# A change to a kernel

A Trainium2 kernel in raw Bass. Each change is traced through the code before it is run; then its result is given, and at the end why.

## The inputs

From the reference program:

~~~python
kernel_name = 'mk_gnn_ffn_d1_gnn_r8_36d904'
_drawn_inputs = setup_inputs
def setup_inputs(seed: int=0):
    np.random.seed(seed)
    _w = jnp.asarray
    def _rec_inputs():
        import jax
        import jax.numpy as jnp
        _gk = jax.random.key(seed)
        x = -0.0002117 + 1 * jax.random.normal(jax.random.fold_in(_gk, 1), (1250, 512), jnp.float32)
        src = jax.random.randint(jax.random.fold_in(_gk, 2), (40000,), 0, 1250, jnp.int32)
        dst = jax.random.randint(jax.random.fold_in(_gk, 3), (40000,), 0, 1250, jnp.int32)
        _o = jnp.argsort(dst, stable=True)
        src = src[_o]
        dst = dst[_o]
        return (x, src, dst)
    x, src, dst = _rec_inputs()
    def _L0_gnn_setup():
        import jax, jax.numpy as jnp
        import numpy as np
        N_NODES = 6250
        N_EDGES = 50000
        IN_DIM = 512
        OUT_DIM = 512
        key = jax.random.key(seed)
        k1, k2, k3, k4 = jax.random.split(key, 4)
        x = jax.random.normal(k1, (N_NODES, IN_DIM), dtype=jnp.float32)
        edge_index = jax.random.randint(k2, (2, N_EDGES), 0, N_NODES, dtype=jnp.int64)
        W = jax.random.normal(k3, (OUT_DIM, IN_DIM), dtype=jnp.float32) / np.sqrt(IN_DIM)
        b = jax.random.normal(k4, (OUT_DIM,), dtype=jnp.float32) * 0.01
        return {'x': x, 'edge_index': edge_index, 'W': W, 'b': b}
    _L0_gnn_all = _L0_gnn_setup()
    _L0_gnn_in = {k: v for k, v in _L0_gnn_all.items() if k in ('W', 'b')}
    del _L0_gnn_all
    def _L0_ffn_setup():
        import jax, jax.numpy as jnp
        import numpy as np
        B, T, D = (4, 1024, 512)
        E, F, CAP = (8, 256, 512)
        key = jax.random.key(seed)
        ks = jax.random.split(key, 6)
        s = 0.02
        return {'x': jax.random.normal(ks[0], (B, T, D), dtype=jnp.float32), 'Wr': jax.random.normal(ks[1], (D, E), dtype=jnp.float32) * s, 'W1': jax.random.normal(ks[2], (E, D, F), dtype=jnp.float32) * s, 'b1': jax.random.normal(ks[3], (E, F), dtype=jnp.float32) * s, 'W2': jax.random.normal(ks[4], (E, F, D), dtype=jnp.float32) * s, 'b2': jax.random.normal(ks[5], (E, D), dtype=jnp.float32) * s}
    _L0_ffn_all = _L0_ffn_setup()
    _L0_ffn_in = {k: v for k, v in _L0_ffn_all.items() if k in ('Wr', 'W1', 'b1', 'W2', 'b2')}
    del _L0_ffn_all
    return {'x': x, 'src': src, 'dst': dst, 'L0_gnn_W': _L0_gnn_in['W'], 'L0_gnn_b': _L0_gnn_in['b'], 'L0_ffn_Wr': _L0_ffn_in['Wr'], 'L0_ffn_W1': _L0_ffn_in['W1'], 'L0_ffn_b1': _L0_ffn_in['b1'], 'L0_ffn_W2': _L0_ffn_in['W2'], 'L0_ffn_b2': _L0_ffn_in['b2']}
def setup_inputs(seed=0):
    import zlib
    import numpy as np
    out = dict(_drawn_inputs(seed))
    spreads = {}
    factors = {'L0_gnn_b': 8.0,
     'L0_ffn_Wr': 8.0,
     'L0_ffn_W1': 8.0,
     'L0_ffn_b1': 52.506,
     'L0_ffn_W2': 8.0,
     'L0_ffn_b2': 64.0}
    for name, (base, spread) in spreads.items():
        noise = np.random.default_rng([zlib.crc32(name.encode()), seed]).standard_normal(out[name].shape)
        drawn = base * np.exp(spread * noise) if base else spread * noise
        out[name] = jnp.asarray(drawn.astype(out[name].dtype))
    for name, factor in factors.items():
        out[name] = (out[name] * factor).astype(out[name].dtype)
    return out
~~~

## The kernel

This version passes the check below. Parts that the changes do not touch are left out, as marked.

~~~python
from contextlib import ExitStack
import numpy as np
import concourse.bass as bass
from concourse import mybir
ALU = mybir.AluOpType
ACT = mybir.ActivationFunctionType
AX = mybir.AxisListType
F32 = mybir.dt.float32
F32R = mybir.dt.float32r
F16 = mybir.dt.float16
I32 = mybir.dt.int32
P = 128
EPS = 1e-5
ROUND = 12582912.0
def gnn_ffn(nc, x, src, dst, gnn_W, gnn_b, Wr, W1, b1, W2, b2, out):
    N, D = x.shape
    E = src.shape[0]
    NX, _, F = W1.shape
    KC = D // P
    FC = F // P
    TP = 125
    T = N // TP
    CAP = min(512, N)
    ROW = E // TP
    WIN = 10
    NW = N // WIN
    HC = 3
    SLOT = HC * P
    NCH = NW * HC
    NB = 5
    WB = NW // NB
    CB = WB * HC
# ... lines 33 to 39 stand in the diff
    SPLIT = [(0, 120), (120, TP)]
    TG = [(0, 4), (4, 8), (8, 10)]
    assert T * TP == N and TP * ROW == E and NX * G16 == P and NW <= P and NB * WB == NW
    with ExitStack() as ctx:
        def sb(name, shape, dt):
            return ctx.enter_context(nc.sbuf_tensor(name, shape, dt))
        def sem(name):
            return ctx.enter_context(nc.semaphore(name))
        ident = sb("ident", [P, P], F32)
        ident16 = sb("ident16", [P, P], F16)
        ones = sb("ones", [P, P], F32)
        ones16 = sb("ones16", [P, P], F16)
        blk = sb("blk", [P, P], F32)
# ... lines 53 to 62 left out
        keyN = sb("keyN", [P, NCH + 1], F16)
        bn = sb("bn", [TP, T, 6], F32)
        mv = sb("mv", [TP, T, 2], F32)
        rstd = sb("rstd", [TP, 3, T], F32)
# ... lines 67 to 69 left out
        degp = sb("degp", [TP, T, NB * 2], F32)
        dis = sb("dis", [TP, 4, T], F32)
        tot = sb("tot", [TP, 2], F32)
        flag = sb("flag", [1, 2], I32)
        bn2 = sb("bn2", [TP, 2, 6], F32)
        mv2 = sb("mv2", [TP, T, 2], F32)
# ... lines 76 to 81 stand in the diff
        wtok = sb("wtok", [TP, T, NX], F32)
        inv_bc = sb("inv_bc", [TP, D], F32)
        onesr = sb("onesr", [1, P], F32R)
        brow = sb("brow", [1, 2, D], F32R)
        base = (nc.sbuf_base + 63) // 64 * 64
        plan = {}
        def at(name, shape, dt, off):
            size = int(np.prod(shape[1:])) * (2 if dt == F16 else 4)
            plan[name] = (off, off + size)
            return nc.alloc_sbuf_tensor_at(name, shape, dt, offset=base + off)
# ... lines 92 to 104 stand in the diff
        grow16 = at("grow16", [TP, ROW], F16, end("grow"))
        gd = at("gd", [NW, SLOT], I32, end("grow16"))
        gs = at("gs", [NW, SLOT], I32, end("gd"))
        ek = at("ek", [NW, 4, SLOT], F32, end("gs"))
        ek16 = at("ek16", [NW, 2, SLOT], F16, end("ek"))
# ... lines 110 to 119 stand in the diff
        iota_n = at("iota_n", [TP, N], F32, end("srcq_f"))
# ... lines 121 to 126 stand in the diff
        xn2 = at("xn2", [TP, 2, D], F32, end("XTl"))
        WrN = at("WrN", [P, KC, NX], F32, end("xn2"))
        Wrh = at("Wrh", [P, KC, NX, G16], F32R, end("WrN"))
        Wrl = at("Wrl", [P, KC, NX, G16], F32R, end("Wrh"))
        LG = at("LG", [P, N], F32, end("Wrl"))
# ... lines 132 to 135 left out
        W1h, W1l, W2h, W2l = [], [], [], []
        for n, off in enumerate((plan["HB"][0], plan["OHN"][0])):
            W1h.append(at(f"W1h{n}", [P, KC, F], F32R, off))
            W1l.append(at(f"W1l{n}", [P, KC, F], F32R, end(f"W1h{n}")))
# ... lines 140 to 151 stand in the diff
        TR = banks[0:2]
        psX = ctx.enter_context(nc.psum_tensor("psX", [P, 3, 512], F32))
        psY = ctx.enter_context(nc.psum_tensor("psY", [P, 2, 512], F32))
# ... lines 155 to 160 stand in the diff
        s_x = [sem(f"s_x{i}") for i in range(5)]
        s_W = sem("s_W")
# ... lines 163 to 169 left out
        s_grow = sem("s_grow")
        s_start = sem("s_start")
        s_gath = sem("s_gath")
        s_ek = sem("s_ek")
        s_kps = sem("s_kps")
# ... lines 175 to 181 left out
        s_std = sem("s_std")
        s_nmr = sem("s_nmr")
# ... lines 184 to 187 left out
        s_bc = sem("s_bc")
        s_bcv = sem("s_bcv")
# ... lines 190 to 192 left out
        s_blk = sem("s_blk")
        s_m = sem("s_m")
# ... lines 195 to 200 stand in the diff
        s_gend = sem("s_gend")
        s_tot = sem("s_tot")
# ... lines 203 to 215 left out
        s_res = sem("s_res")
# ... lines 217 to 231 left out
        s_lg = sem("s_lg")
        s_max = sem("s_max")
        s_exp = sem("s_exp")
        s_ind = sem("s_ind")
        s_m16 = sem("s_m16")
# ... lines 237 to 245 left out
        s_w1l = sem("s_w1l")
        s_w2l = sem("s_w2l")
        s_mm1 = sem("s_mm1")
        s_gelu = sem("s_gelu")
        s_hh = sem("s_hh")
        s_hl = sem("s_hl")
        s_mm2 = sem("s_mm2")
# ... lines 253 to 259 stand in the diff
        dst_v = dst.rearrange("(r c) -> r c", c=ROW)
        src_v = src.rearrange("(r c) -> r c", c=ROW)
        block = ctx.enter_context(nc.Block())
        @block.sync
        def _(sp):
# ... lines 265 to 270 stand in the diff
                sp.dma_start(src_e[a:b, :], src_v[a:b, :]).then_inc(s_src, 16)
            sp.dma_start(b1row[:], b1.rearrange("e (f p) -> (e f) p", p=P)).then_inc(s_b1, 16)
            sp.wait_ge(s_counts, 1)
            for i in range(5):
                for a, b in SPLIT:
                    sp.dma_start(X1[a:b, 2 * i:2 * i + 2, :], x_v[a:b, 2 * i:2 * i + 2, :]).then_inc(s_x1[i], 16)
                if i == 0:
                    sp.dma_start(WrN[:], Wr.rearrange("(c p) e -> p c e", p=P)).then_inc(s_Wr, 16)
            for e in range(NX):
                if e >= 2:
                    sp.wait_ge(s_w1l, e - 1)
# ... lines 282 to 297 left out
        def _(pool):
# ... lines 299 to 316 left out
            pool.memset(blk[:], 1.0).then_inc(s_blk, 1)
# ... lines 318 to 321 left out
            pool.affine_select(out=blk_v, in_=blk_v, compare_op=ALU.is_ge, fill=0.0, base=0,
                               pattern=[[-G16, NX], [0, G16]], channel_multiplier=1).then_inc(s_blk, 1)
# ... lines 324 to 329 stand in the diff
                pool.iota(iota_n[:], pattern=[[1, N]], base=0, channel_multiplier=0,
                          allow_small_or_imprecise_dtypes=True).then_inc(s_giota, 1)
            pool.wait_ge(s_counts, 1)
            pool.memset(b2z[:], 0.0).then_inc(s_b2z, 1)
            def low(to, full, high, done):
                pool.tensor_tensor(to, full, high.bitcast(F32), ALU.subtract).then_inc(done, 1)
            def low_w1(e):
                if e >= 2:
                    pool.wait_ge(s_mm1, NP * (e - 1))
# ... lines 339 to 361 left out
        def _(act):
# ... lines 363 to 365 left out
            for c in range(KC):
                if c:
                    act.wait_ge(s_ssq, c)
                act.activation(Wsq[:], Wn[:, c, :], ACT.Square, accum_out=wsc[:, 0, c:c + 1]).then_inc(s_ssq, 1)
            act.wait_ge(s_ssq, KC)
# ... lines 371 to 379 stand in the diff
                act.wait_ge(s_tr, c + 1)
                act.activation(WTh[:, c, :], TR[c % 2][:], ACT.Copy).then_inc(s_hi, 1)
            def high_x(t):
# ... lines 383 to 385 left out
                act.activation(XNh[:, t % 2, :, :].rearrange("p a c -> p (a c)"), TR[t % 2][:, 0:KC * TP],
                               ACT.Copy).then_inc(s_hi, 1)
# ... lines 388 to 404 stand in the diff
            for b in range(NB):
                for k, (g0, g1) in enumerate(SETS):
# ... lines 407 to 413 stand in the diff
            act.wait_ge(s_counts, 1)
            act.activation(dis[:, 2, :], dis[:, 1, :], ACT.Sqrt).then_inc(s_droot, 1)
            act.wait_ge(s_dis, 1)
            for t in range(T):
                act.activation(HDh[:, t, :], HB[:, t, :], ACT.Copy, scale=dis[:, 3, t:t + 1]).then_inc(s_hdh, 1)
            def high_w1(e):
                if e >= 2:
                    act.wait_ge(s_mm1, NP * (e - 1))
# ... lines 422 to 432 left out
            def root2(t):
                act.wait_ge(s_var2, t + 1)
                act.activation(rs2[:, 1, t:t + 1], rs2[:, 0, t:t + 1], ACT.Sqrt).then_inc(s_std2, 1)
# ... lines 436 to 441 left out
            def high_x2(t):
                act.wait_ge(s_tr2, t + 1)
# ... lines 444 to 461 stand in the diff
            act.wait_ge(s_b1c, 1)
            for e in range(NX):
                for i, (f, a, b) in enumerate(PIECES):
                    n = e * NP + i
                    act.wait_ge(s_mm1, n + 1)
# ... lines 467 to 470 left out
                    act.activation(HG[:, i % 2, 0:b - a], psX[:, i % 3, 0:b - a], ACT.Gelu,
                                   bias=b1col[:, e * FC + f:e * FC + f + 1]).then_inc(s_gelu, 1)
# ... lines 473 to 479 left out
        def _(dve):
            chain = [0]
            def link(ins):
                chain[0] += 1
                ins.then_inc(s_link, 1)
                dve.wait_ge(s_link, chain[0])
# ... lines 486 to 488 left out
            dve.tensor_scalar(diag16[:], ident16[0:TP, 0:TP], dst_e[:, 0:1], None, ALU.mult).then_inc(s_diag, 1)
            def stats(t):
                dve.wait_ge(s_x[t // 2], 32)
# ... lines 492 to 501 stand in the diff
                                         ALU.mult).then_inc(s_nmr, 1)
            dve.wait_ge(s_rowps, 1)
            dve.wait_ge(s_const, 3)
            link(dve.tensor_scalar(cmp16[0:TP, 0:TP], psS[0:TP, 0:TP], win0[0:TP, :], None, ALU.is_lt, ALU.add,
                                   accum_out=sm[0:TP, 0:1]))
            link(dve.tensor_scalar(sm[0:TP, 1:2], sm[0:TP, 0:1], -1.0, 0.0, ALU.add, ALU.max))
# ... lines 508 to 513 stand in the diff
                                   accum_out=sm[0:TP, 2:3]))
            link(dve.scalar_tensor_tensor(sm[0:TP, 3:4], sm[0:TP, 1:2], float(ROW), sm[0:TP, 2:3], ALU.mult, ALU.add))
            link(dve.tensor_scalar(sm[0:TP, 4:5], sm[0:TP, 3:4], float(E - SLOT), None, ALU.min))
            dve.tensor_copy(smi[0:NW, 1:2], sm[0:NW, 4:5]).then_inc(s_start, 1)
# ... lines 518 to 525 left out
            for c in range(KC):
                dve.tensor_scalar(Wn[:, c, :], Wn[:, c, :], wsc[:, 6, c:c + 1], None, ALU.mult).then_inc(s_wscale, 1)
            for c in range(KC):
# ... lines 529 to 537 stand in the diff
            link(dve.tensor_scalar(ek[:, 1, :], gs[:], 1.0 / TP, 0.5 / TP - 0.5, ALU.mult, ALU.add))
            link(dve.tensor_scalar(ek[:, 2, :], ek[:, 1, :], ROUND, -ROUND, ALU.add, ALU.add))
# ... lines 540 to 546 stand in the diff
            def low_x(t):
                dve.wait_ge(s_hi, KC + t + 1)
# ... lines 549 to 593 stand in the diff
            general = dve.value_load(flag[0:1, 0:1], min_val=0, max_val=1)
# ... lines 595 to 600 stand in the diff
                with dve.Fori(0, T) as q:
                    dve.wait_ge(s_gsrc, q + 1)
                    dve.wait_ge(s_gmm, q * (5 * ROW // 2) + 1)
                    dve.tensor_scalar(srcq_f[:], src_f[:], iota_n[:, bass.ds(q * TP, 1)], None,
                                      ALU.subtract).then_inc(s_gsrc, 1)
                    dve.wait_ge(s_gsrc, q + 2)
                    dve.tensor_copy(junk[:, 0:1], win0[:])
                    with dve.Fori(0, 5) as d:
                        with dve.Fori(0, ROW // 2) as c:
                            step = (q * 5 + d) * (ROW // 2) + c
                            dve.wait_ge(s_gmm, step + 1)
                            for k in range(2):
                                dve.tensor_scalar(ohs[:, k, 0:TP], iota_n[:, 0:TP], srcq_f[:, bass.ds(c * 2 + k, 1)],
                                                  None, ALU.is_equal)
                                last = dve.tensor_scalar(ohd[:, k, :], iota_n[:, bass.ds(d * DC, DC)],
# ... lines 616 to 627 left out
                for t in range(T):
                    own = AT2[0:TP, t, t * TP:(t + 1) * TP]
# ... lines 630 to 653 left out
            def low_x2(t):
                dve.wait_ge(s_hi2, t + 1)
                to = XTl[:, :, t * TP:(t + 1) * TP]
                dve.tensor_tensor(to, TR[t % 2][:, 0:KC * TP].rearrange("p (c n) -> p c n", c=KC),
                                  XTh[:, :, t * TP:(t + 1) * TP].bitcast(F32), ALU.subtract).then_inc(s_lo2, 1)
            for t in range(T):
# ... lines 660 to 664 left out
                dve.scalar_tensor_tensor(tmp, H[t % 2][0:TP, :], 0.0, inv_bc[:], ALU.max, ALU.mult).then_inc(s_res, 1)
                dve.wait_ge(s_res, t + 1)
                link(dve.scalar_tensor_tensor(X1[:, t, :], tmp, dis[:, 3, t:t + 1], X1[:, t, :], ALU.mult, ALU.add))
# ... lines 668 to 687 stand in the diff
            link(dve.tensor_scalar(lows[:, 0, 1:2], sel[:, 5:6], 1.0 / G16, None, ALU.mult))
            for r in range(ROUNDS):
# ... lines 690 to 703 stand in the diff
            dve.wait_ge(s_exp, 1)
            link(dve.tensor_tensor_scan(LG[:], CL[:], CL[:], 0.0, ALU.bypass, ALU.add))
            link(dve.scalar_tensor_tensor(LG[:], LG[:], sel[:, 8:9], CL[:], ALU.is_le, ALU.mult))
            link(dve.tensor_tensor(LG[:], LG[:], GE[:], ALU.add))
            link(dve.reciprocal(sel[:, 9:10], sel[:, 2:3]))
            dve.scalar_tensor_tensor(EX[:], EX[:], sel[:, 9:10], LG[:], ALU.mult, ALU.mult).then_inc(s_w, 1)
# ... lines 710 to 719 left out
            for e in range(NX):
                for t in range(T):
# ... lines 722 to 725 left out
                    dve.scalar_tensor_tensor(X1[:, t, :], O4[n % 4][0:TP, :], wtok[:, t, e:e + 1], X1[:, t, :],
                                             ALU.mult, ALU.add).then_inc(s_acc, 1)
        @block.tensor
        def _(pe):
            pe.wait_ge(s_diag, 1)
            pe.wait_ge(s_const, 1)
            pe.matmul(psS[0:TP, 0:TP], ones16[0:TP, 0:TP], diag16[:], start=True, stop=True).then_inc(s_rowps, 1)
            pe.wait_ge(s_gb, 16)
            pe.wait_ge(s_ident, 2)
# ... lines 735 to 740 stand in the diff
                    pe.wait_ge(s_wscale, o + 1)
                    last = pe.transpose(TR[c % 2][:, o * P:(o + 1) * P], Wn[:, o, c * P:(c + 1) * P], ident[:])
                last.then_inc(s_tr, 1)
            pe.wait_ge(s_wscale, KC + 1)
            pe.wait_ge(s_const, 3)
            for k in range(2):
                for c in range(KC):
                    last = pe.matmul(H[k][0:TP, c * P:(c + 1) * P], ones[:, 0:TP], dscale[:, k, c, :], start=True, stop=True)
            last.then_inc(s_bc, 1)
            def turn(t):
                pe.wait_ge(s_xn, t + 1)
                pe.wait_ge(s_lo, KC + t - 1)
                for c in range(KC):
                    last = pe.transpose(TR[t % 2][:, c * TP:(c + 1) * TP], HB[:, t, c * P:(c + 1) * P],
                                        ident[0:TP, 0:TP])
                last.then_inc(s_tr, 1)
            def project(t):
                pe.wait_ge(s_lo, KC + t + 1)
                if t < 2:
                    pe.wait_ge(s_bcv, 2)
                else:
                    pe.wait_ge(s_hb, t - 1)
                for n, (a, w) in enumerate(((XNh, WTh), (XNl, WTh), (XNh, WTl))):
                    for c in range(KC):
                        last = pe.matmul(H[t % 2][0:TP, :], a[:, t % 2, c, :], w[:, c, :],
                                         start=(n == 0 and c == 0), stop=False)
                for k in range(2):
                    last = pe.matmul(H[t % 2][0:TP, :], onesr[:, 0:TP], brow[:, k, :], start=False, stop=(k == 1))
# ... lines 769 to 780 stand in the diff
                    turn(t + 2)
            pe.wait_ge(s_m, TP)
# ... lines 783 to 789 stand in the diff
                    for g in range(g0, g1):
# ... lines 791 to 798 stand in the diff
            pe.wait_ge(s_flag, 1)
            general = pe.value_load(flag[0:1, 0:1], min_val=0, max_val=1)
            with pe.If(general):
                DC = N // 5
                pe.matmul(psS[0:1, 0:1], tot[:, 0:1], ones[0:TP, 0:1], start=True, stop=True).then_inc(s_gmm, 1)
                with pe.Fori(0, T) as q:
                    with pe.Fori(0, 5) as d:
# ... lines 806 to 812 left out
                        with pe.Fori(1, ROW // 2) as c:
                            pe.wait_ge(s_goh, group * (ROW // 2) + c + 1)
                            pe.matmul(psS[0:TP, 0:DC], ohs[:, 0, 0:TP], ohd[:, 0, :], start=False, stop=False,
                                      skip_group_check=True)
# ... lines 817 to 822 stand in the diff
                if t >= 2:
                    pe.wait_ge(s_res, t - 1)
                cols = slice(t * TP, (t + 1) * TP)
                for q in range(T):
                    for n, part in enumerate((HDh, HDl)):
                        if t == 0:
                            pe.wait_ge((s_hdh, s_hdl)[n], q + 1)
                        if q == T - 1 and n == 1:
                            with pe.If(general):
                                for q2 in range(T):
                                    for part2 in (HDh, HDl):
                                        pe.matmul(H[t % 2][0:TP, :], AT2[0:TP, q2, cols], part2[:, q2, :], start=False,
                                                  stop=False, skip_group_check=True)
                        last = pe.matmul(H[t % 2][0:TP, :], AT[0:TP, q, cols], part[:, q, :],
                                         start=(q == 0 and n == 0), stop=(q == T - 1 and n == 1))
                last.then_inc(s_agg, 1)
            def turn2(t):
                pe.wait_ge(s_xn2, t + 1)
                if t >= 2:
                    pe.wait_ge(s_lo2, t - 1)
                for c in range(KC):
                    last = pe.transpose(TR[t % 2][:, c * TP:(c + 1) * TP], xn2[:, t % 2, c * P:(c + 1) * P],
                                        ident[0:TP, 0:TP])
                last.then_inc(s_tr2, 1)
            def logits(g):
# ... lines 848 to 886 stand in the diff
                for t in range(T):
                    n = e * T + t
                    if n >= 4:
                        pe.wait_ge(s_acc, n - 3)
                    for k, (z, w) in enumerate(((Hh, W2h), (Hl, W2h), (Hh, W2l))):
                        for f in range(FC):
                            last = pe.matmul(O4[n % 4][0:TP, :], z[:, e % 2, f, t * TP:(t + 1) * TP],
# ... lines 894 to 901 stand in the diff
                    last = pe.transpose(O4[g][0:TP, (t - t0) * P:(t - t0 + 1) * P], EX[:, t * TP:(t + 1) * TP], ident[:])
                last.then_inc(s_wT, 1)
            pe.wait_ge(s_b2, 16)
            pe.wait_ge(s_wtok, 3)
            for t in range(T):
                if t >= 4:
                    pe.wait_ge(s_b2a, t - 3)
                pe.matmul(O4[t % 4][0:TP, :], EX[:, t * TP:(t + 1) * TP], b2z[:], start=True, stop=True).then_inc(s_b2p, 1)
            pe.wait_ge(s_b2a, T)
# ... lines 911 to 917 stand in the diff
    from concourse.bass_utils import run_bass_kernel_spmd as _run
# ... lines 919 to 927 left out
~~~

## The check

Each version is built for the chip and then run in the instruction-level simulator with its race detector on. The run must end, and the outputs must be finite and agree with the reference within bounds. A version can fail by a data race, a semaphore race, a deadlock, NaN or inf, wrong values, a read of memory that it has not written, or a refusal by the build. The simulator fills memory that was never written with NaN and refuses most reads of bytes that still belong to an earlier tile. The race detector takes semaphore waits and drains, with what follows from them, as order. Queue order serves between TensorE's matmuls and transposes, except in the row-tile case below; on another engine it does not order a compute instruction's write after an earlier compute instruction's read, whatever the distance. It also counts as data races, when nothing orders them, two engines on one PSUM bank and 32-partition quadrant, reads included; two matmuls from different row tiles of one tiling mode into one bank and quadrant; and two Pool instructions in which different Q7 cores both read or both write the same 16 partitions, the cores being counted from each operand's start partition. A wait on an engine's compute instruction covers its earlier compute instructions. Most reads of SBUF or PSUM bytes last written under another tensor's name are refused, padding included.

## Change 1, to the kernel above

~~~diff
--- before.py
+++ after.py
@@ -33,7 +33,10 @@
     GW = 5
     KEYS = WIN + 2
     NK = T * WIN
+    QA = 5
     SETS = [(0, 3), (3, 5)]
+    NROOM = 272
+    NPARTS = [(0, 2 * CB), (2 * CB, NROOM), (NROOM, NCH)]
     HSCALE = 16384.0
     G16 = 16
     ROUNDS = 7
@@ -76,6 +79,7 @@
         rs2 = sb("rs2", [TP, 4, T], F32)
         b1row = sb("b1row", [NX * FC, P], F32)
         b1col = sb("b1col", [P, NX * FC], F32)
+        mx = sb("mx", [P, 8], F32)
         sel = sb("sel", [P, 16], F32)
         cnt = sb("cnt", [P, ROUNDS, 4], F32)
         lows = sb("lows", [P, ROUNDS + 1, 2], F32)
@@ -92,13 +96,15 @@
         def end(name):
             return (plan[name][1] + 63) // 64 * 64
         AT = at("AT", [P, T, N + 6], F16, 0)
-        HB = at("HB", [TP, T, D], F32, end("AT"))
-        XNh = at("XNh", [P, 2, KC, TP], F32R, end("HB"))
+        XNh = at("XNh", [P, 2, KC, TP], F32R, 0)
         XNl = at("XNl", [P, 2, KC, TP], F32R, end("XNh"))
         WTh = at("WTh", [P, KC, D], F32R, end("XNl"))
         WTl = at("WTl", [P, KC, D], F32R, end("WTh"))
-        OHM = at("OHM", [P, P, NCH], F16, end("WTl"))
-        OHN = at("OHN", [P, 2, NK, CB], F16, end("OHM"))
+        assert end("WTl") <= end("AT")
+        HB = at("HB", [TP, T, D], F32, end("AT"))
+        OHM = at("OHM", [P, P, NCH], F16, end("HB"))
+        OHN = at("OHN", [P, NK, NROOM], F16, end("OHM"))
+        room = nc.sbuf_usable_end - base
         Wn = at("Wn", [P, KC, D], F32, plan["OHN"][0])
         Wsq = at("Wsq", [P, D], F32, end("Wn"))
         grow = at("grow", [TP, ROW], I32, end("Wsq"))
@@ -110,10 +116,9 @@
         dscale = at("dscale", [P, 2, KC, P], F32, end("ek16"))
         cmp16 = at("cmp16", [TP, ROW], F16, end("dscale"))
         assert end("cmp16") <= end("OHN")
-        HDh = at("HDh", [TP, T, D], F16, plan["XNh"][0])
+        HDh = at("HDh", [TP, T, D], F16, plan["OHN"][0])
         HDl = at("HDl", [TP, T, D], F16, end("HDh"))
-        assert end("HDl") <= plan["OHM"][0]
-        AT2 = at("AT2", [P, T, N + 6], F16, plan["OHN"][0])
+        AT2 = at("AT2", [P, T, N + 6], F16, end("HDl"))
         dst_f = at("dst_f", [TP, ROW], F32, plan["OHM"][0])
         src_f = at("src_f", [TP, ROW], F32, end("dst_f"))
         srcq_f = at("srcq_f", [TP, ROW], F32, end("src_f"))
@@ -121,6 +126,7 @@
         ohs = at("ohs", [TP, 2, P], F16, end("iota_n"))
         ohd = at("ohd", [TP, 2, N // 5], F16, end("ohs"))
         atp = at("atp", [TP, N // 5], F32, end("ohd"))
+        assert end("AT2") <= room
         X1 = at("X1", [TP, T, D], F32, plan["OHM"][0])
         XTh = at("XTh", [P, KC, N], F32R, end("X1"))
         XTl = at("XTl", [P, KC, N], F32R, end("XTh"))
@@ -140,12 +146,12 @@
             W2h.append(at(f"W2h{n}", [P, FC, D], F32R, end(f"W1l{n}")))
             W2l.append(at(f"W2l{n}", [P, FC, D], F32R, end(f"W2h{n}")))
         Hh = at("Hh", [P, 2, FC, N], F32R, 0)
-        Hl = at("Hl", [P, 2, FC, N], F32R, plan["XNh"][0])
         HG = at("HG", [P, 2, 512], F32, end("W2l0"))
-        assert end("Hh") <= plan["HB"][0] and end("Hl") <= plan["OHM"][0] and end("HG") <= plan["XNh"][0]
-        EX = at("EX", [P, N], F32, end("W2l1"))
+        assert end("Hh") <= plan["HB"][0] and end("HG") <= plan["OHM"][0]
+        Hl = at("Hl", [P, 2, FC, N], F32R, end("W2l1"))
+        EX = at("EX", [P, N], F32, end("Hl"))
         GE = at("GE", [P, N], F32, end("EX"))
-        assert end("GE") <= end("OHN"), (end("GE"), end("OHN"))
+        assert end("GE") <= room
         CL = at("CL", [P, N], F32, end("Hh"))
         assert end("CL") <= plan["HB"][0]
         banks = [ctx.enter_context(nc.psum_tensor(f"bank{i}", [P, 512], F32)) for i in range(3)]
@@ -155,6 +161,7 @@
         H = [banks[2], psY[:, 0, :]]
         O4 = [banks[0], banks[1], banks[2], psY[:, 0, :]]
         psS = psY[:, 1, :]
+        LP = [psX[:, 2, :], psY[:, 0, :], banks[2]]
         psS16 = psS.bitcast(F16)
         AB = [psX, psY]
         s_dst = sem("s_dst")
@@ -195,6 +202,8 @@
         s_n = sem("s_n")
         s_set = sem("s_set")
         s_at = sem("s_at")
+        s_at2 = sem("s_at2")
+        s_own = sem("s_own")
         s_src = sem("s_src")
         s_gsrc = sem("s_gsrc")
         s_gp = sem("s_gp")
@@ -253,7 +262,8 @@
         s_acc = sem("s_acc")
         s_out = sem("s_out")
         sets = len(SETS)
-        PIECES = [(f, a, b) for f in range(FC) for a, b in ((0, 500), (500, 1000), (1000, N))]
+        PIECES = [(f, a, b) for a, b in ((0, 500), (500, 1000), (1000, N)) for f in range(FC)]
+        TURNS = {2: {7: 0}, 3: {9: 1}, 4: {}, 5: {4: 2}, 6: {7: 3}, 7: {9: 4}, 8: {11: 5}, 10: {6: 6}}
         NP = len(PIECES)
         x_v = x.rearrange("(t p) d -> p t d", p=TP)
         out_v = out.rearrange("(t p) d -> p t d", p=TP)
@@ -265,6 +275,8 @@
             for a, b in SPLIT:
                 sp.dma_start(dst_e[a:b, :], dst_v[a:b, :]).then_inc(s_dst, 16)
             for i in range(5):
+                if i == 1:
+                    sp.wait_ge(s_grow, 16)
                 for a, b in SPLIT:
                     sp.dma_start(HB[a:b, 2 * i:2 * i + 2, :], x_v[a:b, 2 * i:2 * i + 2, :]).then_inc(s_x[i], 16)
             for a, b in SPLIT:
@@ -324,6 +336,13 @@
             pool.wait_ge(s_blk, 3)
             pool.affine_select(out=blk_v, in_=blk_v, compare_op=ALU.is_ge, fill=0.0, base=G16 - 1,
                                pattern=[[G16, NX], [0, G16]], channel_multiplier=-1).then_inc(s_blk, 1)
+            for b in range(NB):
+                pool.wait_ge(s_at, 2 * b + 2)
+                if b == NB - 1:
+                    pool.wait_ge(s_at2, 1)
+                for t in (2 * b, 2 * b + 1):
+                    own = AT[0:TP, t, t * TP:(t + 1) * TP]
+                    pool.tensor_tensor(own, own, ident16[0:TP, 0:TP], ALU.add).then_inc(s_own, 1)
             pool.wait_ge(s_flag, 1)
             general = pool.value_load(flag[0:1, 0:1], min_val=0, max_val=1)
             with pool.If(general):
@@ -371,9 +390,9 @@
             act.activation(wsc[:, 1, :], wsc[:, 0, :], ACT.Sqrt, scale=float(D)).then_inc(s_wroot, 1)
             def root(g):
                 act.wait_ge(s_var, g + 1)
-                act.activation(rstd[:, 1, 5 * g:5 * g + 5], rstd[:, 0, 5 * g:5 * g + 5], ACT.Sqrt).then_inc(s_std, 1)
+                act.activation(rstd[:, 1, 2 * g:2 * g + 2], rstd[:, 0, 2 * g:2 * g + 2], ACT.Sqrt).then_inc(s_std, 1)
             def norm(t):
-                act.wait_ge(s_nmr, t // 5 + 1)
+                act.wait_ge(s_nmr, t // 2 + 1)
                 act.activation(HB[:, t, :], HB[:, t, :], ACT.Identity, bias=nmr[:, t:t + 1],
                                scale=rstd[:, 2, t:t + 1]).then_inc(s_xn, 1)
             def high_w(c):
@@ -388,17 +407,18 @@
             def hidden(t):
                 act.wait_ge(s_h, t + 1)
                 act.activation(HB[:, t, :], H[t % 2][0:TP, :], ACT.Copy).then_inc(s_hb, 1)
-            root(0)
+            for g in range(3):
+                root(g)
             for c in range(KC):
                 high_w(c)
-            for t in range(3):
-                norm(t)
+            norm(0)
+            norm(1)
             for t in range(T):
                 high_x(t)
-                if t == 1:
-                    root(1)
-                if t + 3 < T:
-                    norm(t + 3)
+                if t + 2 < T:
+                    norm(t + 2)
+                if t < 2:
+                    root(t + 3)
                 if t >= 1:
                     hidden(t - 1)
             hidden(T - 1)
@@ -407,7 +427,7 @@
                     act.wait_ge(s_set, 2 * b + k + 1)
                     ps = AB[k][0:TP, :, 0:GW * NK].rearrange("p g (w q d) -> p q g w d", q=T, d=WIN)
                     d0 = (b * 5 + g0) * GW * WIN
-                    for q in range(T):
+                    for q in range(T if b < NB - 1 else QA):
                         to = AT[0:TP, q, d0:d0 + (g1 - g0) * GW * WIN].rearrange("p (g w d) -> p g w d", w=GW, d=WIN)
                         last = act.activation(to, ps[:, q], ACT.Copy, accum_out=degp[:, q, 2 * b + k:2 * b + k + 1])
                     last.then_inc(s_at, 1)
@@ -444,18 +464,19 @@
                 act.activation(XTh[:, :, t * TP:(t + 1) * TP],
                                TR[t % 2][:, 0:KC * TP].rearrange("p (c n) -> p c n", c=KC), ACT.Copy).then_inc(s_hi2, 1)
             for t in range(T):
+                if t >= 2:
+                    high_x2(t - 2)
                 root2(t)
                 norm2(t)
                 if t == 4:
                     high_w1(0)
                 if t == 5:
                     high_w2(0)
-                if t >= 1:
-                    high_x2(t - 1)
+            high_x2(T - 2)
             high_x2(T - 1)
             for g, (t0, t1) in enumerate(TG):
                 act.wait_ge(s_lgp, g + 1)
-                act.activation(LG[:, t0 * TP:t1 * TP], psX[:, g, 0:(t1 - t0) * TP], ACT.Copy).then_inc(s_lg, 1)
+                act.activation(LG[:, t0 * TP:t1 * TP], LP[g][:, 0:(t1 - t0) * TP], ACT.Copy).then_inc(s_lg, 1)
             act.wait_ge(s_max, 1)
             act.activation(EX[:], LG[:], ACT.Exp, bias=sel[:, 1:2], accum_out=sel[:, 2:3]).then_inc(s_exp, 1)
             high_w1(1)
@@ -492,10 +513,10 @@
                 link(dve.bn_stats(bn[:, t, :], HB[:, t, :]))
                 link(dve.bn_aggr(mv[:, t, :], bn[:, t, :]))
             def variances(g):
-                a, b = 5 * g, 5 * g + 5
+                a, b = 2 * g, 2 * g + 2
                 dve.tensor_scalar(rstd[:, 0, a:b], mv[:, a:b, 1], EPS, None, ALU.add).then_inc(s_var, 1)
             def scales(g):
-                a, b = 5 * g, 5 * g + 5
+                a, b = 2 * g, 2 * g + 2
                 dve.wait_ge(s_std, g + 1)
                 link(dve.reciprocal(rstd[:, 2, a:b], rstd[:, 1, a:b]))
                 dve.scalar_tensor_tensor(nmr[:, a:b], mv[:, a:b, 0], -1.0, rstd[:, 2, a:b], ALU.mult,
@@ -508,6 +529,7 @@
             dve.tensor_copy(smi[0:TP, 0:1], sm[0:TP, 1:2]).then_inc(s_rr, 1)
             for t in range(2):
                 stats(t)
+            variances(0)
             dve.wait_ge(s_grow, 16)
             link(dve.tensor_copy(grow16[:], grow[:]))
             link(dve.tensor_scalar(cmp16[:], grow16[:], win0[0:TP, :], None, ALU.is_lt, ALU.add,
@@ -529,9 +551,13 @@
                 dve.tensor_scalar(dscale[:, 0, c, :], ident[:], wsc[:, 7, c:c + 1], None, ALU.mult)
                 last = dve.tensor_scalar(dscale[:, 1, c, :], ident[:], wsc[:, 5, c:c + 1], None, ALU.mult)
             last.then_inc(s_wscale, 1)
-            for t in range(2, 5):
-                stats(t)
-            variances(0)
+            def pair(g):
+                stats(2 * g)
+                stats(2 * g + 1)
+                variances(g)
+            pair(1)
+            scales(0)
+            pair(2)
             dve.wait_ge(s_gath, 32)
             link(dve.tensor_scalar(ek[:, 0, :], gd[:], win0[0:NW, :], None, ALU.subtract))
             link(dve.tensor_scalar(ek[:, 0, :], ek[:, 0, :], -1.0, float(WIN), ALU.max, ALU.min))
@@ -540,7 +566,6 @@
             dve.scalar_tensor_tensor(ek16[:, 0, :], ek[:, 2, :], -float(TP), gs[:], ALU.mult, ALU.add).then_inc(s_ek, 1)
             dve.scalar_tensor_tensor(ek16[:, 1, :], ek[:, 2, :], float(KEYS), ek[:, 0, :], ALU.mult,
                                      ALU.add).then_inc(s_ek, 1)
-            scales(0)
             def low_w(c):
                 dve.wait_ge(s_hi, c + 1)
                 dve.tensor_tensor(WTl[:, c, :], TR[c % 2][:], WTh[:, c, :].bitcast(F32), ALU.subtract).then_inc(s_lo, 1)
@@ -549,45 +574,56 @@
                 dve.tensor_tensor(XNl[:, t % 2, :, :].rearrange("p a c -> p (a c)"), TR[t % 2][:, 0:KC * TP],
                                   XNh[:, t % 2, :, :].rearrange("p a c -> p (a c)").bitcast(F32),
                                   ALU.subtract).then_inc(s_lo, 1)
-            for c in range(KC):
-                low_w(c)
-            dve.wait_ge(s_bc, 1)
-            dve.tensor_copy(onesr[:], ones[0:1, :])
-            link(dve.tensor_copy(brow[:, 0, :], H[0][0:1, :]))
-            dve.tensor_tensor(brow[:, 1, :], H[0][0:1, :], brow[:, 0, :].bitcast(F32), ALU.subtract).then_inc(s_bcv, 1)
-            dve.tensor_copy(inv_bc[:], H[1][0:TP, :]).then_inc(s_bcv, 1)
-            for t in range(5, T):
-                stats(t)
-            variances(1)
-            low_x(0)
+            def bias_row():
+                dve.wait_ge(s_bc, 1)
+                dve.tensor_copy(onesr[:], ones[0:1, :])
+                link(dve.tensor_copy(brow[:, 0, :], H[0][0:1, :]))
+                dve.tensor_tensor(brow[:, 1, :], H[0][0:1, :], brow[:, 0, :].bitcast(F32),
+                                  ALU.subtract).then_inc(s_bcv, 1)
+                dve.tensor_copy(inv_bc[:], H[1][0:TP, :]).then_inc(s_bcv, 1)
+            low_w(0)
+            low_w(1)
             dve.wait_ge(s_kps, 1)
             for k, to in ((0, keyM), (1, keyN)):
                 last = dve.tensor_copy(to[:, 0:NCH].rearrange("p (w h) -> p h w", h=HC),
                                        psS16[:, k * HC * (NW + 1):(k + 1) * HC * (NW + 1)].rearrange(
                                            "p (h w) -> p h w", h=HC)[:, :, 0:NW])
             link(last)
-            scales(1)
-            done = 1
+            between = {1: (low_w, 2), 4: (low_w, 3), 7: (low_x, 0), 8: (scales, 1), 9: (bias_row,), 12: (pair, 3),
+                       18: (low_x, 1), 20: (scales, 2), 26: (pair, 4), 30: (scales, 3), 36: (low_x, 2), 40: (scales, 4),
+                       54: (low_x, 3), 71: (low_x, 4), 88: (low_x, 5), 105: (low_x, 6), 122: (low_x, 7),
+                       TP + 26: (low_x, 8), TP + 53: (low_x, 9)}
+            def aside(j):
+                if j in between:
+                    step, *which = between[j]
+                    step(*which)
             for j in range(TP):
                 dve.tensor_scalar(OHM[:, j, :], keyM[:, 0:NCH], float(j), None, ALU.is_equal).then_inc(s_m, 1)
-                if j % 12 == 11 and done < T:
-                    low_x(done)
-                    done += 1
-            for b in range(NB):
-                if b >= 2:
-                    dve.wait_ge(s_set, 2 * b - 2)
+                aside(j)
+            for n0, n1 in NPARTS:
+                if n0 == NROOM:
+                    dve.wait_ge(s_set, 4)
                 for n in range(NK):
                     key = float(n // WIN * KEYS + n % WIN)
-                    last = dve.tensor_scalar(OHN[:, b % 2, n, :], keyN[:, b * CB:(b + 1) * CB], key, None, ALU.is_equal)
+                    last = dve.tensor_scalar(OHN[:, n, n0 % NROOM:(n1 - 1) % NROOM + 1], keyN[:, n0:n1], key, None,
+                                             ALU.is_equal)
+                    if n0 == 0:
+                        aside(TP + n)
                 last.then_inc(s_n, 1)
+            for k, (g0, g1) in enumerate(SETS):
+                dve.wait_ge(s_set, 2 * NB - 1 + k)
+                ps = AB[k][0:TP, :, 0:GW * NK].rearrange("p g (w q d) -> p q g w d", q=T, d=WIN)
+                d0 = ((NB - 1) * 5 + g0) * GW * WIN
+                for q in range(QA, T):
+                    to = AT[0:TP, q, d0:d0 + (g1 - g0) * GW * WIN].rearrange("p (g w d) -> p g w d", w=GW, d=WIN)
+                    last = dve.tensor_scalar(to, ps[:, q], 1.0, None, ALU.mult, ALU.add,
+                                             accum_out=degp[:, q, 2 * NB - 2 + k:2 * NB - 1 + k])
+            last.then_inc(s_at2, 1)
+            dve.wait_ge(s_at2, 1)
             dve.wait_ge(s_at, 2 * NB)
             link(dve.tensor_reduce(dis[:, 0, :], degp[:], AX.X, ALU.add))
             dve.tensor_reduce(tot[:, 0:1], dis[:, 0, :], AX.X, ALU.add).then_inc(s_tot, 1)
             link(dve.tensor_scalar(dis[:, 1, :], dis[:, 0, :], 1.0, None, ALU.add))
-            for t in range(T):
-                own = AT[0:TP, t, t * TP:(t + 1) * TP]
-                last = dve.tensor_tensor(own, own, ident16[0:TP, 0:TP], ALU.add)
-            link(last)
             dve.wait_ge(s_totps, 1)
             dve.tensor_scalar(flag[:, 0:1], psS[0:1, 0:1], float(E), None, ALU.not_equal).then_inc(s_flag, 1)
             dve.wait_ge(s_flag, 1)
@@ -595,6 +631,7 @@
             with dve.If(general):
                 dve.wait_ge(s_src, 32)
                 dve.wait_ge(s_giota, 1)
+                dve.wait_ge(s_own, T)
                 dve.tensor_copy(dst_f[:], dst_e[:]).then_inc(s_gev, 1)
                 dve.tensor_copy(src_f[:], src_e[:]).then_inc(s_gsrc, 1)
                 DC = N // 5
@@ -668,20 +705,26 @@
                 link(dve.bn_stats(bn2[:, t % 2, :], X1[:, t, :]))
                 link(dve.bn_aggr(mv2[:, t, :], bn2[:, t % 2, :]))
                 dve.tensor_scalar(rs2[:, 0, t:t + 1], mv2[:, t, 1:2], EPS, None, ALU.add).then_inc(s_var2, 1)
+                if t >= 2:
+                    low_x2(t - 2)
                 dve.wait_ge(s_std2, t + 1)
                 link(dve.reciprocal(rs2[:, 2, t:t + 1], rs2[:, 1, t:t + 1]))
                 dve.scalar_tensor_tensor(rs2[:, 3, t:t + 1], mv2[:, t, 0:1], -1.0, rs2[:, 2, t:t + 1], ALU.mult,
                                          ALU.mult).then_inc(s_nmr2, 1)
-                if t >= 1:
-                    low_x2(t - 1)
+            low_x2(T - 2)
             low_x2(T - 1)
             dve.wait_ge(s_b1T, 1)
             dve.tensor_copy(b1col[:], psS[:, 256:256 + NX * FC]).then_inc(s_b1c, 1)
-            dve.wait_ge(s_lg, len(TG))
-            dve.tensor_reduce(sel[:, 0:1], LG[:], AX.X, ALU.max)
-            link(dve.tensor_reduce(lows[:, 0, 0:1], LG[:], AX.X, ALU.min))
+            for g, (t0, t1) in enumerate(TG):
+                dve.wait_ge(s_lg, g + 1)
+                cols = LG[:, t0 * TP:t1 * TP]
+                dve.tensor_reduce(mx[:, g:g + 1], cols, AX.X, ALU.max)
+                last = dve.tensor_reduce(mx[:, 4 + g:5 + g], cols, AX.X, ALU.min)
+            link(last)
+            dve.tensor_reduce(sel[:, 0:1], mx[:, 0:len(TG)], AX.X, ALU.max)
+            link(dve.tensor_reduce(lows[:, 0, 0:1], mx[:, 4:4 + len(TG)], AX.X, ALU.min))
             dve.tensor_scalar(sel[:, 1:2], sel[:, 0:1], -1.0, None, ALU.mult).then_inc(s_max, 1)
-            link(dve.tensor_tensor(sel[:, 3:4], sel[:, 0:1], lows[:, 0, 0:1], ALU.subtract))
+            dve.tensor_tensor(sel[:, 3:4], sel[:, 0:1], lows[:, 0, 0:1], ALU.subtract)
             link(dve.scalar_tensor_tensor(sel[:, 4:5], lows[:, 0, 0:1], -1.0, sel[:, 0:1], ALU.mult, ALU.max))
             link(dve.tensor_scalar(sel[:, 4:5], sel[:, 4:5], 1e-6, 1e-30, ALU.mult, ALU.add))
             link(dve.scalar_tensor_tensor(sel[:, 5:6], sel[:, 3:4], 1.001, sel[:, 4:5], ALU.mult, ALU.add))
@@ -690,14 +733,16 @@
                 link(dve.scalar_tensor_tensor(cnt[:, r, 0:1], jcol[:, 0:1], lows[:, r, 1:2], lows[:, r, 0:1], ALU.mult,
                                               ALU.add))
                 link(dve.tensor_scalar(GE[:], LG[:], cnt[:, r, 0:1], None, ALU.is_ge, ALU.add, accum_out=cnt[:, r, 1:2]))
-                dve.tensor_scalar(cnt[:, r, 2:3], cnt[:, r, 1:2], float(CAP), None, ALU.is_ge).then_inc(s_ind, 1)
+                dve.tensor_scalar(cnt[:, r, 2:3], cnt[:, r, 1:2], float(CAP), -1.0 / G16, ALU.is_ge,
+                                  ALU.add).then_inc(s_ind, 1)
+                link(dve.tensor_scalar(lows[:, r + 1, 1:2], lows[:, r, 1:2], 1.0 / G16, None, ALU.mult))
                 dve.wait_ge(s_m16, r + 1)
-                link(dve.tensor_scalar(cnt[:, r, 3:4], psS[:, 300 + r:301 + r], -1.0, None, ALU.add))
-                link(dve.tensor_scalar(lows[:, r + 1, 1:2], lows[:, r, 1:2], 1.0 / G16, None, ALU.mult))
-                link(dve.scalar_tensor_tensor(lows[:, r + 1, 0:1], cnt[:, r, 3:4], lows[:, r, 1:2], lows[:, r, 0:1],
-                                              ALU.mult, ALU.add))
+                link(dve.scalar_tensor_tensor(lows[:, r + 1, 0:1], psS[:, 300 + r:301 + r], lows[:, r, 1:2],
+                                              lows[:, r, 0:1], ALU.mult, ALU.add))
             low_t, step = lows[:, ROUNDS, 0:1], lows[:, ROUNDS - 1, 1:2]
-            link(dve.scalar_tensor_tensor(sel[:, 6:7], step, 2.0, low_t, ALU.mult, ALU.add))
+            link(dve.scalar_tensor_tensor(sel[:, 10:11], low_t, -1.0, low_t, ALU.mult, ALU.max))
+            link(dve.scalar_tensor_tensor(sel[:, 11:12], sel[:, 10:11], 1.2e-7, low_t, ALU.mult, ALU.add))
+            link(dve.scalar_tensor_tensor(sel[:, 6:7], step, 2.0, sel[:, 11:12], ALU.mult, ALU.add))
             link(dve.tensor_scalar(GE[:], LG[:], sel[:, 6:7], None, ALU.is_ge, ALU.add, accum_out=sel[:, 7:8]))
             link(dve.scalar_tensor_tensor(CL[:], LG[:], low_t, GE[:], ALU.is_ge, ALU.subtract))
             link(dve.tensor_scalar(sel[:, 8:9], sel[:, 7:8], -1.0, float(CAP), ALU.mult, ALU.add))
@@ -735,6 +780,14 @@
             pe.wait_ge(s_rr, 1)
             pe.transpose(psS[:, 256:256 + KC], gb4[:], ident[0:KC, 0:KC]).then_inc(s_gbT, 1)
             for c in range(KC):
+                if c == 2:
+                    pe.wait_ge(s_ek, 2)
+                    for k in range(2):
+                        for h in range(HC):
+                            to = (k * HC + h) * (NW + 1)
+                            last = pe.transpose(psS16[:, to:to + NW], ek16[:, k, h * P:(h + 1) * P],
+                                                ident16[0:NW, 0:NW])
+                    last.then_inc(s_kps, 1)
                 if c >= 2:
                     pe.wait_ge(s_lo, c - 1)
                 for o in range(KC):
@@ -769,12 +822,6 @@
                 last.then_inc(s_h, 1)
             turn(0)
             turn(1)
-            pe.wait_ge(s_ek, 2)
-            for k in range(2):
-                for h in range(HC):
-                    to = (k * HC + h) * (NW + 1)
-                    last = pe.transpose(psS16[:, to:to + NW], ek16[:, k, h * P:(h + 1) * P], ident16[0:NW, 0:NW])
-            last.then_inc(s_kps, 1)
             for t in range(T):
                 project(t)
                 if t + 2 < T:
@@ -783,7 +830,7 @@
             pe.wait_ge(s_pad, 1)
             pe.wait_ge(s_hb, T)
             for b in range(NB):
-                pe.wait_ge(s_n, b + 1)
+                pe.wait_ge(s_n, sum(n0 < (b + 1) * CB for n0, _ in NPARTS[:2]))
                 for k, (g0, g1) in enumerate(SETS):
                     if b:
                         pe.wait_ge(s_at, 2 * b - 1 + k)
@@ -791,8 +838,10 @@
                         for w in range(GW):
                             for h in range(HC):
                                 i = (g * GW + w) * HC + h
+                                if b * CB + i == NROOM:
+                                    pe.wait_ge(s_n, len(NPARTS))
                                 last = pe.matmul(AB[k][:, g - g0, w * NK:(w + 1) * NK], OHM[:, :, b * CB + i],
-                                                 OHN[:, b % 2, :, i], start=(h == 0), stop=(h == HC - 1))
+                                                 OHN[:, :, (b * CB + i) % NROOM], start=(h == 0), stop=(h == HC - 1))
                     last.then_inc(s_set, 1)
             pe.wait_ge(s_tot, 1)
             pe.matmul(psS[0:1, 0:1], tot[:, 0:1], ones[0:TP, 0:1], start=True, stop=True).then_inc(s_totps, 1)
@@ -817,6 +866,7 @@
                             pe.matmul(psS[0:TP, 0:DC], ohs[:, 1, 0:TP], ohd[:, 1, :], start=False, stop=False,
                                       skip_group_check=True).then_inc(s_gmm, 1)
             pe.wait_ge(s_counts, 1)
+            pe.wait_ge(s_own, T)
             pe.wait_ge(s_b1, 16)
             pe.transpose(psS[:, 256:256 + NX * FC], b1row[:], ident[0:NX * FC, 0:NX * FC]).then_inc(s_b1T, 1)
             def aggregate(t):
@@ -848,39 +898,47 @@
                 t0, t1 = TG[g]
                 pe.wait_ge(s_lo2, t1)
                 pe.wait_ge(s_wrs, 1)
+                if g:
+                    pe.wait_ge(s_res, T)
                 cols = slice(t0 * TP, t1 * TP)
                 for n, (w, a) in enumerate(((Wrh, XTh), (Wrl, XTh), (Wrh, XTl))):
                     for c in range(KC):
-                        last = pe.matmul(psX[:, g, 0:(t1 - t0) * TP], w[:, c, :, :].rearrange("p e j -> p (e j)"),
+                        last = pe.matmul(LP[g][:, 0:(t1 - t0) * TP], w[:, c, :, :].rearrange("p e j -> p (e j)"),
                                          a[:, c, cols], start=(n == 0 and c == 0), stop=(n == 2 and c == KC - 1))
                 last.then_inc(s_lgp, 1)
-            aggregate(0)
-            for t in range(1, T):
+            def hidden_piece(e, i, rounds=()):
+                f, a, b = PIECES[i]
+                n = e * NP + i
+                if n == 0:
+                    pe.wait_ge(s_w1l, 1)
+                elif n == 2:
+                    pe.wait_ge(s_lg, 1)
+                elif n >= 3:
+                    pe.wait_ge(s_gelu, n - 2)
+                for k, (w, z) in enumerate(((W1h, XTh), (W1l, XTh), (W1h, XTl))):
+                    for c in range(KC):
+                        last = pe.matmul(psX[:, i % 3, 0:b - a], w[e % 2][:, c, f * P:(f + 1) * P],
+                                         z[:, c, a:b], start=(k == 0 and c == 0), stop=(k == 2 and c == KC - 1))
+                        if (k * KC + c) in rounds:
+                            r = rounds[k * KC + c]
+                            pe.wait_ge(s_ind, r + 1)
+                            pe.matmul(psS[:, 300 + r:301 + r], blk[:], cnt[:, r, 2:3], start=True, stop=True
+                                      ).then_inc(s_m16, 1)
+                last.then_inc(s_mm1, 1)
+            def hidden_layer(e):
+                pe.wait_ge(s_w1l, e + 1)
+                for i in range(NP):
+                    hidden_piece(e, i)
+            for t in range(T):
                 aggregate(t)
-                turn2(t - 1)
-                if t == 6:
-                    logits(0)
+                if t >= 2:
+                    turn2(t - 2)
+            logits(0)
+            turn2(T - 2)
+            hidden_piece(0, 0)
             turn2(T - 1)
             logits(1)
             logits(2)
-            def hidden_layer(e, rounds):
-                pe.wait_ge(s_w1l, e + 1)
-                for i, (f, a, b) in enumerate(PIECES):
-                    n = e * NP + i
-                    if n >= 3:
-                        pe.wait_ge(s_gelu, n - 2)
-                    elif n == 0:
-                        pe.wait_ge(s_lg, len(TG))
-                    for k, (w, z) in enumerate(((W1h, XTh), (W1l, XTh), (W1h, XTl))):
-                        for c in range(KC):
-                            last = pe.matmul(psX[:, i % 3, 0:b - a], w[e % 2][:, c, f * P:(f + 1) * P],
-                                             z[:, c, a:b], start=(k == 0 and c == 0), stop=(k == 2 and c == KC - 1))
-                    last.then_inc(s_mm1, 1)
-                    if i < len(rounds):
-                        r = rounds[i]
-                        pe.wait_ge(s_ind, r + 1)
-                        pe.matmul(psS[:, 300 + r:301 + r], blk[:], cnt[:, r, 2:3], start=True, stop=True
-                                  ).then_inc(s_m16, 1)
             def output_layer(e):
                 pe.wait_ge(s_w2l, e + 1)
                 pe.wait_ge(s_hl, NP * (e + 1))
@@ -894,8 +952,10 @@
                                              w[e % 2][:, f, :], start=(k == 0 and f == 0), stop=(k == 2 and f == FC - 1))
                     last.then_inc(s_mm2, 1)
             pe.wait_ge(s_blk, 4)
-            hidden_layer(0, range(0, 4))
-            hidden_layer(1, range(4, ROUNDS))
+            for n in range(1, 2 * NP):
+                if n == NP:
+                    pe.wait_ge(s_w1l, 2)
+                hidden_piece(n // NP, n % NP, TURNS.get(n, {}))
             pe.wait_ge(s_w, 1)
             for g, (t0, t1) in enumerate(TG):
                 for t in range(t0, t1):
@@ -911,7 +971,7 @@
             for e in range(NX):
                 output_layer(e)
                 if e + 2 < NX:
-                    hidden_layer(e + 2, ())
+                    hidden_layer(e + 2)
 _INS = ['x', 'src', 'dst', 'L0_gnn_W', 'L0_gnn_b', 'L0_ffn_Wr', 'L0_ffn_W1', 'L0_ffn_b1', 'L0_ffn_W2', 'L0_ffn_b2']
 def kernel(**inputs):
     import concourse.bacc as _bacc
~~~

### Trace

1. Hunks in order.
 - Constants `QA`, `NROOM`, `NPARTS`; new tensor `mx`.
 - `XNh/XNl/WTh/WTl` move onto `AT`; `HB`, `OHM` and a single `OHN` ring of 272 slots follow. `HDh/HDl` move onto `OHN`, with `AT2` behind them; `Hl`, `EX`, `GE` follow `W2l1`.
 - `LP` banks for the logits; new semaphores `s_at2`, `s_own`; `PIECES` reordered; `TURNS` added.
 - SP waits `s_grow` before the x loads with i>=1.
 - Pool takes over the identity add on `AT`.
 - ACT: norms in pairs; only `q < QA` in the last `AT` batch; logits read from `LP`.
 - DVE: pairs, the `between` table, `OHN` in three parts, the last batch's `q >= QA`, `low_x2` later, max/min per group, shorter search rounds.
 - PE: key transposes earlier, `OHN` ring, `logits`, `hidden_piece`.

2. Space. N=1250, T=10, NW=125, NCH=375, CB=75, NK=100.
 - `AT` is 10*1256*2=25120 bytes, so it ends at 25152 when rounded up. `XNh` ends at 4032, `XNl` at 8064, `WTh` at 16256 and `WTl` at 24448, so that assert holds.
 - `HB` ends at 45632, `OHM` (96000) at 141632, and `OHN` (100*272*2=54400) at 196032.
 - The old layout was 25152+20480+24448+96000+30000, about 196080, so the total does not grow.
 - `AT2`: 141632+20480+25120=187232. `GE`: 141632+16384+20000+5000+5000 with rounding is about 188.1K. Both lie below 196032.
 - `HG` ends at 41536+4096=45632, equal to `OHM`'s start. The prints fit.

3. `AT` over the weights: can ACT overwrite `WTh` while PE reads it? The first `AT` write follows `hidden(T - 1)`, which waits `s_h` 10. That is raised by the last matmul of `project(9)`, which had waited `s_lo` 14. The readers and the `low_*` writers are therefore finished.

4. `OHN` ring. Part 0 fills slots 0..149, part 1 fills 150..271, and part 2 (keys 272..374) fills slots 0..102 after `dve.wait_ge(s_set, 4)`.
 - `s_set` 4 means batches 0 and 1 (columns 0..149) have finished, so the slots are free.
 - PE waits `s_n` 1 for b=0 and b=1. It waits 2 for b=2, whose columns are 150..224. In b=3 (225..299) it waits 3 exactly at 272.
 - Part 2 needs only `s_set` 4, so no cycle forms.

5. The `between` table: does DVE wait on something it issues later?
 - `low_x(0)` at j=7 needs `high_x(0)`, which needs `turn(0)` and `norm(0)`; `scales(0)` came earlier.
 - `project(0)` needs `s_bcv` 2 from j=9.
 - ACT then does `norm(2)` (`scales(1)`, j=8) and `root(3)` (`pair(3)`, j=12) before `high_x(1)`, which j=18 wants.
 - `root(4)` needs `pair(4)` at j=26, before `low_x(2)` at j=36.
 - `scales(3)` at j=30 and `scales(4)` at j=40 find their roots issued.
 - `low_x(9)` falls at TP+53, inside part 0. No cycle appears.

6. Key transposes at c==2: DVE runs `low_w(0)`, `low_w(1)` and then waits `s_kps` 1. PE needs only `s_ek` 2 there, set before `low_w`. The c=3 transposes need `s_lo` 2, also already issued. The `gbT` consumers between are left out, so nothing is inferred from them.

7. Pool's identity add.
 - For b it waits `s_at` 2b+2; tiles 2b and 2b+1 occupy columns 250b..250b+249, exactly batch b.
 - For b=4, rows q=8 and 9 are DVE's, hence `pool.wait_ge(s_at2, 1)`.
 - Operands are SBUF only, legal on Pool. Each core works in its own partitions.
 - PE waits `s_own` T before `aggregate`, so that read is ordered.

8. The last `AT` batch, b=4, is now split between two engines.
 - ACT keeps `act.wait_ge(s_set, 2 * b + k + 1)`, which is 9 for k=0 and 10 for k=1. It reads `ps[:, q]` for `q in range(QA)`, that is 0..4.
 - DVE does `dve.wait_ge(s_set, 2 * NB - 1 + k)`, also 9 and 10, and reads `ps[:, q]` for 5..9.
 - `AB[0]` is `psX`, [P, 3, 512] fp32, one 2 KiB bank per g. The view is `"p g (w q d) -> p q g w d"`, and every q slice spans all three g banks on partitions 0..124, hence all four quadrants.

9. Does any line order those reads?
 - The `AT` and `degp` destinations are disjoint: q 0..4 against q 5..9. The SBUF side is clean.
 - For PSUM, at `s_set` 9 ACT's q=0 touches `psX` banks 0, 1 and 2, and DVE's q=5 touches the same three. At 10 the pair repeats on `psY` banks 0 and 1.
 - DVE's `dve.wait_ge(s_at, 2 * NB)` stands after its ten reads. ACT has no wait on `s_at2` between them.
 - DVE's earlier `dve.wait_ge(s_set, 4)` covers PE and, through PE's `s_at` waits, ACT's batch 0, and PE's `s_at` waits stop at 8 (b=4,k=1: `2*4-1+1`), which covers ACT only through batch 3. Batch 4 stays unordered.
 - The Trainium skill's PSUM page says ScalarE reading alongside VectorE on one bank and quadrant collides even at disjoint columns, and that colliding readers mostly get wrong data. The check counts reads too.
 - So this is a bank conflict on every schedule. It occurs in the main path, not under `general`.

10. Later places, briefly.
 - `logits(0)` uses `psX` bank 2, `hidden_piece(0, 0)` bank 0, and piece 1 bank 1. Piece 2 waits `s_lg` 1 before bank 2.
 - `logits(1)` and `logits(2)` wait `s_res` T, so the `H` banks have been read.
 - The first piece reads columns 0..499, covered by `s_lo2` 4 from `logits(0)`.
 - `sel[:, 3:4]` lost its link, but the following `link` waits on a later DVE instruction before `sel[:, 5:6]` reads it.
 - With `-1/G16` in each of 16 rows, the `blk` sum gives the count minus 1, as the removed add did.

11. Weighing: layout, ring and waits close on the printed lines. The one fault found is ACT and DVE reading the same PSUM banks in the last `AT` batch, certain because both start from the same `s_set` value. The forecast is a data race by bank conflict, with no deadlock or build refusal expected ahead of it.

Verdict before the run: it fails with a data race (chance of passing: 4 in 100).

### Result

The version failed with a data race.

~~~text
PsumBankConflict: PSUM bank conflict (core 0): Activation READ(psX) and the earlier DVE READ(psX) both use PSUM bank 3, partitions 0-31, and nothing orders them: the earlier instruction is DVE instruction #519 and engine Activation is only synchronized with DVE instructions through #514.
Prior Instruction I-1660 : DVE TensorScalarPtr out=[dt.float16@AT_49_set+12304:[[12560, 125], [1, 150]], dt.float32@degp_set+98:[[100, 125], [1, 1]]] in=[dt.float32@psX_set+90:[[1536, 125], [512, 3], [100, 5], [1, 10]], 1] op0=AluOpType.mult reverse0=False op1=AluOpType.add reverse1=False apply_transpose=False is_tensor_scalar_addr=False is_scalar_tensor_tensor=False is_tensor_tensor_scan=False negate_second_output=False 
Current Instruction I-634 : ACT Activation wait:S[s_set]>=9 out=[dt.float16@AT_49_set+1000:[[12560, 125], [1, 150]], dt.float32@degp_set+8:[[100, 125], [1, 1]]] in=[dt.float32@psX_set:[[1536, 125], [512, 3], [100, 5], [1, 10]], 0, 1, 0] func=ActivationFunctionType.Copy 
~~~

## Trying a fix

Step 9 found this. Activation I-634 is ACT's q=0 after `s_set` 9; DVE I-1660, offset 90, is q=9; the conflict is on PSUM bank 3. DVE needs an order after ACT per tensor: `s_at` 9, then 10, retains the q split.

~~~diff
--- before.py
+++ after.py
@@ -612,5 +612,5 @@
                 last.then_inc(s_n, 1)
             for k, (g0, g1) in enumerate(SETS):
-                dve.wait_ge(s_set, 2 * NB - 1 + k)
+                dve.wait_ge(s_at, 2 * NB - 1 + k)
                 ps = AB[k][0:TP, :, 0:GW * NK].rearrange("p g (w q d) -> p q g w d", q=T, d=WIN)
                 d0 = ((NB - 1) * 5 + g0) * GW * WIN
~~~

In batch 4 ACT raises `s_at` to 9 after its `psX` reads and to 10 after `psY`, so DVE reads `psX` while ACT is at most on `psY`. PE's order follows through ACT's own `s_set` waits. ACT needs nothing from DVE's ten copies, so no cycle forms. The remaining risk is a later fault that the first one hid, for example in Pool's read of `ident16` or another left-out line. Chance of passing: 83 in 100.

The patched version passed the check.

The pass confirms that waiting on `s_at` 9 and 10 closes the conflict in the simulator; the patched version was not run on a chip. It cures the fault: the q split stays, and DVE can still read `psX` while ACT reads `psY`. What is given up is both engines starting on one set together. "ACT needs nothing" holds for ACT's batch 4 copies; its later `act.wait_ge(s_counts, 1)` still stands. Pool's read of `ident16` is itself printed in the diff, so it is not a left-out line as the try has it; what is left out are the lines that write `ident16`.

## Why change 1 failed

The rule is the Trainium skill's PSUM page, matching the check's statement: two engines may not be on one bank and quadrant at once, reads included. Before the change ACT alone evacuated every set into `AT`, so no second reader existed.

The fault is real on a chip: that page measured a ScalarE read together with a VectorE read raising `PSUM_COLLISION`, with wrong data.

The trace in hindsight. Steps 8 and 9 decided it: the `s_set` thresholds are equal, every q slice enters the same banks, and no wait stands between the two readers.

Step 6 holds in "The c=3 transposes need `s_lo` 2, also already issued": `pe.wait_ge(s_lo, c - 1)` asks 1 at c=2 and 2 at c=3, and DVE issues `low_w(0)` and `low_w(1)` before it waits `s_kps` 1. `low_w(1)` in turn waits `s_hi` 2 from ACT's `high_w(1)`, and the order closes. That step left the `gbT` consumers open because their lines are left out.

Step 10 holds in "The first piece reads columns 0..499, covered by `s_lo2` 4 from `logits(0)`": four tiles of 125 columns are 500.

The patched version keeps layout, ring and `between` unchanged, and its pass supports steps 2 to 6 in the simulator.

To carry over. When the evacuation of one PSUM set is split between ScalarE and VectorE, check that the split falls on bank or quadrant boundaries or that a semaphore orders the two readers; disjoint columns of a bank are not enough.
